# Graph network layers: edge attention, then three neighbour sums over nodes

A Trainium2 kernel in Tile, and a series of changes to it. Each change is traced through the code, then its result is given.

`chunked` cuts the 100000 edges into `NCK` = 53 chunks of `CK` = 15 tiles of 128 edges, and `general` serves inputs that do not fit that form. In the stages s2, s3 and s4, `neighbours` has Pool gather the source rows of each tile into a rotating `g` slot. PE multiplies each tile by a one-hot matrix that Vector built one chunk ahead (for chunk 0, at its start), and accumulates a chunk in one `sum` bank. The dense work of earlier chunks waits in the list `work` and is popped at the ten tile positions in `between`, where PE, Activation, Vector and SP carry it out. Tile derives the semaphores and slot waits from the accesses, and each tag hands out its slots in the written order.

## The inputs

The reference program's inputs, by name, type and shape:

~~~text
x: float32 [6250, 256]
src: int32 [100000]
dst: int32 [100000]
L0_gnn_Wq: float32 [256, 256]
L0_gnn_bq: float32 [256]
L0_gnn_Wk: float32 [256, 256]
L0_gnn_bk: float32 [256]
L0_gnn_Wv: float32 [256, 256]
L0_gnn_bv: float32 [256]
L0_gnn_Wo: float32 [256, 256]
L0_gnn_bo: float32 [256]
L0_gnn_W1: float32 [256, 512]
L0_gnn_b1: float32 [512]
L0_gnn_W2: float32 [512, 256]
L0_gnn_b2: float32 [256]
L0_gnn_bn1_g: float32 [256]
L0_gnn_bn1_b: float32 [256]
L0_gnn_bn2_g: float32 [256]
L0_gnn_bn2_b: float32 [256]
L1_gnn_w1: float32 [256, 512]
L1_gnn_b1: float32 [512]
L1_gnn_eps1: float32 []
L1_gnn_w2: float32 [512, 512]
L1_gnn_b2: float32 [512]
L1_gnn_eps2: float32 []
L1_gnn_w3: float32 [512, 256]
L1_gnn_b3: float32 [256]
L1_gnn_eps3: float32 []
~~~

## The kernel

This version passes the check below. Parts that the changes do not touch are left out, as marked.

~~~python
import math
from contextlib import ExitStack
from functools import partial
from types import SimpleNamespace
import concourse.bass as bass
import concourse.tile as tile
from concourse import mybir
from concourse._compat import with_exitstack
FT = mybir.dt.float32
BF = mybir.dt.bfloat16
I32 = mybir.dt.int32
AF = mybir.ActivationFunctionType
OP = mybir.AluOpType
AX = mybir.AxisListType
EN = mybir.EngineType
PSUM = bass.MemoryType.PSUM
DRAM = bass.MemoryType.DRAM
P = 128
NN = 6250
NE = 100000
D = 256
H = 8
C = D // H
BIG = 3.0e38
FB = 125
NFB = 50
NCK = 53
CK = 15
CE = CK * P
STEP = 1891
BACK = 29
LASTW = 112
W0 = D + H
SPLIT = 112
DONE = [118 * c - 48 for c in range(NCK)]
PLAN = """
# ... lines 37 to 39 left out
product8:2 apart1:0 turn:3 node0:1 own_w0:1 hot_t0:1 add8:2 node1:1 product12:2 add9:2 node2:1
turned:3 node3:1 own_w1:1 own_s:0 at:1 hot0:0 add10:2 hot1:0 add11:2 add12:2 gathered0:1 add13:2
gathered1:1 add14:2 weight0:1 hot_t1:0 weight1:1 project0:3 weight2:1 weight3:1 project1:3 own_w2:1 exp_ps:1
total0:2 project2:3 total1:2 exp_g:1 product0:1 own_w3:1 project3:3 hot_b1:0
"""
NB = 49
NP = NB * P
LAST = NN - (NB - 1) * P
NT = 784
NEP = NT * P
PADKEY = NP
EP, ER = 112, 7
NCH = 16
UPC = 52
NU = NCH * UPC
NUK = 7
SLOTS = UPC * P
CLAMPED = "block numbers are clamped to the last block on the chip"
GROUPS = [range(g, min(g + 7, NB)) for g in range(0, NB, 7)]
@with_exitstack
def gnn_kernel(ctx: ExitStack, tc: tile.TileContext, a: dict, out: bass.AP):
    nc = tc.nc
    ctx.enter_context(nc.allow_non_contiguous_dma(reason="small loads of columns"))
    const = ctx.enter_context(tc.tile_pool(name="const", bufs=1))
    dram = ctx.enter_context(tc.tile_pool(name="dram", bufs=1, space=DRAM))
    iota = const.tile([P, P], FT, name="iota")
    nc.gpsimd.iota(iota, pattern=[[1, P]], base=0, channel_multiplier=0, allow_small_or_imprecise_dtypes=True)
    iota_p = const.tile([P, 1], FT, name="iota_p")
    nc.gpsimd.iota(iota_p, pattern=[[0, 1]], base=0, channel_multiplier=1, allow_small_or_imprecise_dtypes=True)
    ident = const.tile([P, P], FT, name="ident")
    nc.vector.tensor_scalar(ident, iota, iota_p, None, op0=OP.is_equal)
    ones = const.tile([P, P], FT, name="ones")
    nc.vector.memset(ones, 1.0)
    eps = const.tile([P, 1], FT, name="eps")
    nc.vector.memset(eps, 1e-5)
    def row(pool, name, ap, n):
        t = pool.tile([P, n], FT, name=name)
        nc.sync.dma_start(t, bass.AP(tensor=ap.tensor, offset=ap.offset, ap=[[0, P], [1, n]]))
        return t
    def column(pool, name, ap, n):
        t = pool.tile([P, n], FT, name=name)
        nc.sync.dma_start(t, ap.rearrange("(f p) -> p f", p=P))
        return t
    def weight(pool, name, aps):
        k = aps[0].shape[0] // P
        n = sum(ap.shape[1] for ap in aps)
        t = pool.tile([P, k, n], FT, name=name)
        at = 0
        for ap in aps:
            nc.scalar.dma_start(t[:, :, at : at + ap.shape[1]], ap.rearrange("(k p) n -> p k n", p=P))
            at += ap.shape[1]
        return t
    def halves(engine, to, of):
        for s in (slice(0, SPLIT), slice(SPLIT, FB)):
            engine.dma_start(to(s), of(s))
    def rows_of(ap, b, n=1):
        return ap[b * FB : (b + n) * FB, :].rearrange("(b p) d -> p b d", p=FB)
    def rsqrt(pool, name, var, n, rows=P):
        t = pool.tile([P, n], FT, name=name)
        nc.scalar.activation(t[:rows], var, AF.Sqrt, bias=eps[:rows])
        nc.vector.reciprocal(t[:rows], t[:rows])
        return t
    def layernorm(pool, xs, n):
        mv = pool.tile([P, n, 2], FT, name="ln_mv")
        for k in range(n):
            st = pool.tile([P, 6], FT, name="ln_st")
# ... lines 106 to 108 left out
        m = pool.tile([P, n], FT, name="ln_m")
        nc.vector.scalar_tensor_tensor(m[:FB], mv[:FB, :, 0], -1.0, r[:FB], op0=OP.mult, op1=OP.mult)
        return r, m
    src_t = const.tile([P, NUK * P], I32, name="src_t")
    loc_t = const.tile([P, NUK * P], FT, name="loc_t")
    fst_t = const.tile([P, NUK * P], FT, name="fst_t")
    nodes = const.tile([1, 56], I32, name="nodes")
    def by_chunk(t):
        return t[:, : NCK * CK].rearrange("p (c j) -> p c j", c=NCK)
    src_c, loc_c, lst_c = by_chunk(src_t), by_chunk(loc_t), by_chunk(fst_t)
    loc_d = dram.tile([NCK, CE], BF, name="loc_d")
    fst_d = dram.tile([NCK, CK, P], FT, name="fst_d")
    h_d = dram.tile([P, 2, NN], FT, name="h_d")
    vs_d = dram.tile([NN, W0], FT, name="vs_d")
    x1_d = dram.tile([NN, D], FT, name="x1_d")
    g0_d = dram.tile([NN, D], FT, name="g0_d")
    z_d = dram.tile([NN, 2 * D], FT, name="z_d")
    y_d = dram.tile([NN, D], FT, name="y_d")
    idx = tc.tile_pool(name="idx", bufs=1)
    cp = idx.__enter__()
    idx_ps = tc.tile_pool(name="idx_ps", bufs=1, space=PSUM)
    cps = idx_ps.__enter__()
    def edges(ap, at, rows, n, step=STEP):
        return bass.AP(tensor=ap.tensor, offset=ap.offset + at, ap=[[step, rows], [1, n]])
    def each(ap, at):
        return bass.AP(tensor=ap.tensor, offset=ap.offset + at, ap=[[STEP, 1], [STEP, NCK - 2]])
    def by_two(engine, to, of):
        for s in (slice(0, 48), slice(48, NCK)):
            engine.dma_start(to[s], of[s])
    src, dst = a["src"], a["dst"]
    srow = cp.tile([NCK, CE], I32, name="srow")
    nc.vector.memset(srow[:, :BACK], 0)
    krow = cp.tile([NCK, CE + 2], I32, name="krow")
    nc.vector.memset(krow[:, : BACK + 1], -1)
    nc.vector.memset(krow[:, CE + 1 :], PADKEY)
    at_n = cp.tile([NCK, 1], I32, name="at_n")
# ... lines 145 to 159 left out
    ahead = cp.tile([1, NCK], I32, name="ahead")
# ... lines 161 to 163 left out
    stop = cp.tile([1, 1], I32, name="stop")
    nc.sync.dma_start(stop, edges(dst, STEP * (NCK - 1), 1, 1))
    line = cp.tile([125, 801], I32, name="line")
# ... lines 167 to 170 left out
    kf = cp.tile([NCK, CE + 2], FT, name="kf")
    nc.vector.tensor_copy(kf, krow)
    sf = cp.tile([NCK, CE], FT, name="sf")
    nc.scalar.copy(sf, srow)
    base = cp.tile([NCK, 1], FT, name="base")
    nc.vector.tensor_copy(base, at_n)
    loc = cp.tile([NCK, CE], FT, name="loc")
    nc.vector.tensor_scalar(loc, kf[:, 1 : CE + 1], base, None, op0=OP.subtract)
    loc_h = cp.tile([NCK, CE], BF, name="loc_h")
    nc.scalar.copy(loc_h, loc)
    by_two(nc.sync, loc_d, loc_h)
    lst = cp.tile([NCK, CK, P], FT, name="lst")
# ... lines 183 to 186 left out
    fst = cp.tile([NCK, CK, P], FT, name="fst")
# ... lines 188 to 192 left out
    for of, to in ((sf, src_c), (loc, loc_c), (lst.rearrange("c j e -> c (j e)"), lst_c)):
        for j0, j1 in ((0, 8), (8, CK)):
            tp = cps.tile([P, 8, NCK], FT, name="idx_tp", bufs=2)
# ... lines 196 to 198 left out
    odd = cp.tile([P, 1], FT, name="odd")
    nc.vector.memset(odd, 0.0)
    fall = cp.tile([125, 800], FT, name="fall")
    nc.vector.tensor_tensor(fall, line[:, 1:], line[:, :800], op=OP.is_lt)
    nc.vector.tensor_reduce(odd[:125], fall, AX.X, OP.add)
    nodes_f = cp.tile([1, NCK + 1], FT, name="nodes_f")
    nc.vector.tensor_copy(nodes_f, nodes[:, : NCK + 1])
    ahead_f = cp.tile([1, NCK], FT, name="ahead_f")
    nc.vector.tensor_copy(ahead_f, ahead)
    bad = cp.tile([1, 3 * NCK + 2], FT, name="bad")
# ... lines 209 to 212 left out
    told = cp.tile([1, NCK], FT, name="told")
# ... lines 214 to 223 left out
    nbad = cp.tile([1, 1], FT, name="nbad")
    nc.vector.tensor_reduce(nbad, bad, AX.X, OP.add)
    nc.vector.tensor_tensor(odd[0:1], odd[0:1], nbad, op=OP.add)
    nodd = cps.tile([1, 1], FT, name="nodd")
    nc.tensor.matmul(nodd, odd, ones[:, 0:1], start=True, stop=True)
    odd_i = cp.tile([1, 1], I32, name="odd_i")
    nc.vector.tensor_copy(odd_i, nodd)
    with (
        tc.tile_pool(name="s0w", bufs=1) as wp,
        tc.tile_pool(name="s0", bufs=2) as sp,
        tc.tile_pool(name="s0_ps", bufs=2, space=PSUM) as pp,
    ):
        w_qk = weight(wp, "w_qk", [a["L0_gnn_Wq"], a["L0_gnn_Wk"]])
        w_v = weight(wp, "w_v", [a["L0_gnn_Wv"]])
        b_qk = wp.tile([P, 2 * D], FT, name="b_qk")
# ... lines 239 to 244 left out
        for b0 in range(0, NFB, 5):
            xg = sp.tile([P, 5, D], FT, name="xg")
            halves(nc.sync, lambda s: xg[s], lambda s: rows_of(a["x"], b0, 5)[s])
            r, m = layernorm(sp, [xg[:FB, k, :] for k in range(5)], 5)
            for k in range(5):
                b = b0 + k
                h0 = sp.tile([P, D], FT, name="h0")
                nc.scalar.activation(h0[:FB], xg[:FB, k, :], AF.Relu, bias=m[:FB, k : k + 1], scale=r[:FB, k : k + 1])
                tp = pp.tile([P, 2, FB], FT, name="tp")
                for f in range(2):
                    nc.tensor.transpose(tp[:, f, :], h0[:FB, f * P : (f + 1) * P], ident[:FB, :FB])
                hb = sp.tile([P, 2, FB], FT, name="hb", bufs=3)
                nc.scalar.copy(hb, tp)
                nc.scalar.dma_start(h_d[:, :, b * FB : (b + 1) * FB], hb)
                qk_ps = pp.tile([P, 2 * D], FT, name="qk_ps")
                v_ps = pp.tile([P, D], FT, name="v_ps", bufs=1)
# ... lines 261 to 264 left out
                qk = sp.tile([P, 2 * D], FT, name="qk")
                nc.vector.tensor_tensor(qk[:FB], qk_ps[:FB], b_qk[:FB], op=OP.add)
                vs = sp.tile([P, W0], FT, name="vs", bufs=3)
                nc.vector.tensor_tensor(vs[:FB, :D], v_ps[:FB], b_v[:FB], op=OP.add)
                qk2 = sp.tile([P, D], FT, name="qk2")
# ... lines 270 to 287 left out
def chunked(ctx, tc, a, out, t):
# ... lines 289 to 294 left out
    def first_nodes():
        got = {}
        def of(c, engine):
            if c in (0, NCK - 1):
                return 0 if c == 0 else NN - LASTW
            if c % 8 == 0 or c == 1:
                c0, c1 = c // 8 * 8, min(c // 8 * 8 + 8, NCK)
                if (engine, c) not in got:
                    _, regs = nc.values_load_multi_w_load_instructions(
                        t.nodes[0:1, c0:c1],
                        engines=[engine],
                        min_val=0,
                        max_val=NN - P,
                        skip_runtime_bounds_check_because="chunks whose rows go past the end take the general path",
                    )
                    got[engine, c] = True
                    got[engine] = regs
            return got[engine][c % 8]
        return of
    def ds(node, c):
        return bass.ds(node, sizes[c])
    def gather(to, table, c, j):
        nc.gpsimd.indirect_dma_start(
            out=to,
            out_offset=None,
            in_=table,
            in_offset=bass.IndirectOffsetOnAxis(ap=src_c[:, c, j : j + 1], axis=0),
        )
    def ruler(pool):
        t = pool.tile([P, 512], FT, name="ruler")
        nc.scalar.copy(t[:, :P], iota)
        nc.scalar.copy(t[:, P : P + 1], iota_p)
        return t[:, : P + 1], t[:, P + 8 :]
    def one_hot(pool, rule, c, **more):
        hot = pool.tile([P, CK, P], FT, name="hot", **more)
        nc.vector.tensor_tensor(
            hot,
            rule[:, None, :P].to_broadcast([P, CK, P]),
            loc_c[:, c, :][:, :, None].to_broadcast([P, CK, P]),
            op=OP.is_equal,
        )
        return hot
    def leaky(t):
        nc.vector.scalar_tensor_tensor(t, t, 0.2, t, op0=OP.mult, op1=OP.max)
    def by_head(ap):
        return bass.AP(tensor=ap.tensor, offset=ap.offset, ap=[[P, CK], [0, H], [1, P]])
    def heads(t):
        return t.rearrange("p (h c) -> p h c", h=H)
    l0 = tc.tile_pool(name="l0", bufs=1)
    wp = l0.__enter__()
    h_t = wp.tile([P, 2, NN], FT, name="h_t")
# ... lines 346 to 352 left out
    stats1 = wp.tile([P, 2, len(parts), 6], FT, name="stats1")
    stats2 = wp.tile([P, 2, len(parts), 6], FT, name="stats2")
    with (
        tc.tile_pool(name="att", bufs=2) as ap,
        tc.tile_pool(name="att_ps", bufs=2, space=PSUM) as pp,
        tc.tile_pool(name="att_rule", bufs=1, space=PSUM) as rp,
    ):
        rule, spare = ruler(rp)
        at_n = spare[:, : CK * 2 * H].rearrange("p (j h) -> p j h", j=CK)
        minus_p = ap.tile([P, 1], FT, name="minus_p", bufs=1)
# ... lines 363 to 367 left out
        def step(f):
            steps[f.__name__] = f
            return f
        def substep(name, f):
            steps[name] = f
        def load(c):
            s = SimpleNamespace(c=c, rows=sizes[c], R=slice(0, sizes[c]))
            s.g = ap.tile([P, CK, W0], FT, name="g", bufs=4)
            for j in range(CK):
                gather(s.g[:, j, :], vs_d, c, j)
            s.fst = ap.tile([CK * H, P], FT, name="fst", bufs=3)
            nc.sync.dma_start(s.fst, by_head(t.fst_d[c]))
            node = first(c, EN.SP)
            s.own = ap.tile([P, W0], FT, name="own", bufs=5)
            nc.sync.dma_start(s.own[s.R], vs_d[ds(node, c), :])
            s.h_own = ap.tile([P, 2, P], FT, name="h_own", bufs=6)
            nc.sync.dma_start(s.h_own[:, :, s.R], t.h_d[:, :, ds(node, c)])
            s.loc_r = ap.tile([P, CE], BF, name="loc_r")
            nc.sync.dma_start(s.loc_r, t.loc_d[c : c + 1, :].to_broadcast([P, CE]))
            s.hot = ap.tile([P, CK, P], FT, name="hot", bufs=3)
            s.hot_b = ap.tile([P, CK, P], BF, name="hot_b")
            s.hot_t = ap.tile([P, CE], BF, name="hot_t")
            s.top = ap.tile([P, CK, H + 1], FT, name="top", bufs=3)
            s.node = ap.tile([P, 2, H], FT, name="node", bufs=3)
            s.rest = ap.tile([P, 2, H], FT, name="rest", bufs=3)
# ... lines 393 to 402 left out
        def hot_b(s, q):
            nc.scalar.copy(s.hot_b[:, halves_of[q], :], s.hot[:, halves_of[q], :])
        def edges_of(q):
            return slice(halves_of[q].start * P, halves_of[q].stop * P)
        def apart(s, q):
            nc.scalar.activation(s.hot_t[:, edges_of(q)], s.loc_r[:, edges_of(q)], AF.Square, bias=minus_p)
        def hot_t(s, q):
            to = s.hot_t[:, edges_of(q)]
            nc.scalar.activation(to, to, AF.Relu, bias=1.0, scale=-1.0)
# ... lines 412 to 415 left out
        def s_e(s):
            s.s_e = ap.tile([P, CK, H], FT, name="s_e")
            nc.scalar.copy(s.s_e, s.g[:, :, D:])
        @step
        def flip(s):
            s.flip = pp.tile([P, P + CK * H], FT, name="flip", bufs=1)
            nc.tensor.transpose(s.flip[: CK * H, :P], s.s_e.rearrange("p j h -> p (j h)"), ident)
        @step
        def scan(s):
            s.up = ap.tile([CK * H, P], FT, name="up")
            nc.vector.tensor_tensor_scan(s.up, s.fst, s.flip[: CK * H, :P], -BIG, OP.add, OP.max)
        @step
        def back(s):
            nc.tensor.transpose(s.flip[:, P:], s.up, ident[: CK * H, : CK * H])
        @step
        def lasts(s):
            nc.scalar.copy(s.top[:, :, H], lst_c[:, s.c, :])
        @step
        def top(s):
# ... lines 435 to 440 left out
            s.top3 = ap.tile([P, CK, 3, H + 1], BF, name="top3")
        def third(of, rest, to, k):
            if k % 2 == 0:
                nc.scalar.copy(to(k // 2), of if k == 0 else rest)
            else:
                nc.vector.tensor_tensor(
                    rest if k == 1 else to(2), of if k == 1 else rest, to(k // 2), op=OP.subtract
                )
# ... lines 449 to 452 left out
        def most(s):
            s.most = pp.tile([P, CK, 3, H + 1], FT, name="most", bufs=1)
# ... lines 455 to 463 left out
        def own_s(s):
            nc.scalar.copy(s.node[s.R, 0, :], s.own[s.R, D:])
        @step
        def by_tile(s):
# ... lines 468 to 470 left out
            s.by_tile = ap.tile([P, CK, H], FT, name="by_tile")
# ... lines 472 to 475 left out
        def none(s):
            nc.vector.tensor_tensor(
                s.by_tile[s.R],
                s.by_tile[s.R],
                s.most[s.R, :, 1, H][:, :, None].to_broadcast([s.rows, CK, H]),
                op=OP.add,
            )
        @step
        def largest(s):
            s.top_s = s.node[s.R, 1, :]
            nc.vector.tensor_reduce(s.top_s, s.by_tile[s.R].rearrange("p j h -> p h j"), AX.X, OP.max)
        @step
        def with_own(s):
            nc.vector.tensor_tensor(s.top_s, s.top_s, s.own[s.R, D:], op=OP.max)
        @step
        def plus_own(s):
            nc.vector.tensor_tensor(s.top_s, s.top_s, s.own[s.R, D:], op=OP.add)
        @step
        def exponent(s):
            leaky(s.top_s)
            s.node3 = ap.tile([P, 3, 2, H], BF, name="node3")
        @step
        def own_w0(s):
            s.w_own = ap.tile([P, H], FT, name="w_own", bufs=3)
            nc.vector.tensor_scalar(s.w_own[s.R], s.own[s.R, D:], 2.0, None, op0=OP.mult)
        @step
        def own_w1(s):
            leaky(s.w_own[s.R])
        @step
        def own_w2(s):
            nc.vector.tensor_tensor(s.w_own[s.R], s.w_own[s.R], s.top_s, op=OP.subtract)
        @step
        def own_w3(s):
            nc.scalar.activation(s.w_own[s.R], s.w_own[s.R], AF.Exp)
        @step
        def at(s):
            s.at_ps = pp.tile([P, 2, 512], FT, name="at_ps", bufs=1)
# ... lines 513 to 530 left out
        def weight0(s):
            nc.vector.tensor_tensor(s.s_e, s.s_e, at_n[:, :, :H], op=OP.add)
        @step
        def weight1(s):
            leaky(s.s_e)
        @step
        def weight2(s):
            nc.vector.tensor_tensor(s.s_e, s.s_e, at_n[:, :, H:], op=OP.subtract)
        @step
        def weight3(s):
            nc.vector.tensor_scalar(s.s_e, s.s_e, 0.0, None, op0=OP.min)
        @step
        def exp_ps(s):
            s.w_e = s.at_e[:, :, :, 0, :H]
            for q, js in enumerate(halves_of):
                nc.scalar.activation(s.w_e[:, q, : js.stop - js.start], s.s_e[:, js, :], AF.Exp)
        @step
        def exp_g(s):
            nc.scalar.activation(s.g[:, :, D:], s.s_e, AF.Exp)
# ... lines 550 to 558 left out
        def add_up(s, j):
            if j == 0:
                s.acc = pp.tile([P, W0], FT, name="acc")
            nc.tensor.matmul(s.acc, s.hot[:, j, :], s.g[:, j, :], start=j == 0, stop=j == CK - 1)
# ... lines 563 to 569 left out
        def total0(s):
            s.total = ap.tile([P, H], FT, name="total")
            nc.vector.tensor_tensor(s.total[s.R], s.acc[s.R, D:], s.w_own[s.R], op=OP.add)
        @step
        def total1(s):
            nc.vector.reciprocal(s.total[s.R], s.total[s.R])
        @step
        def total2(s):
            nc.vector.tensor_tensor(s.w_own[s.R], s.w_own[s.R], s.total[s.R], op=OP.mult)
        def spread(s, w):
            return w[s.R, :, None].to_broadcast([s.rows, H, C])
        @step
        def own_v(s):
            v_own = heads(s.own[s.R, :D])
            nc.vector.tensor_tensor(v_own, v_own, spread(s, s.w_own), op=OP.mult)
        @step
        def att0(s):
            s.att = ap.tile([P, D], FT, name="att")
            nc.vector.tensor_tensor(heads(s.att[s.R]), heads(s.acc[s.R, :D]), spread(s, s.total), op=OP.mult)
        @step
        def att1(s):
            nc.vector.tensor_tensor(s.att[s.R], s.att[s.R], s.own[s.R, :D], op=OP.add)
        @step
        def turn(s):
            s.tp = pp.tile([P, 2, P], FT, name="dense", bufs=1)
            for f in range(2):
                nc.tensor.transpose(s.tp[:, f, s.R], s.att[s.R, f * P : (f + 1) * P], ident[s.R, s.R])
        @step
        def turned(s):
            s.att_t = ap.tile([P, 2, P], FT, name="att_t")
            nc.scalar.copy(s.att_t[:, :, s.R], s.tp[:, :, s.R])
        def project(s, i):
            f, k = divmod(i, 2)
            if i == 0:
                s.o_ps = pp.tile([P, 2, P], FT, name="dense", bufs=1)
            nc.tensor.matmul(
                s.o_ps[:, f, s.R], w_o[:, k, f * P : (f + 1) * P], s.att_t[:, k, s.R], start=k == 0, stop=k == 1
            )
# ... lines 608 to 621 left out
        def store_h(s):
            nc.scalar.copy(h_t[:, :, ds(first(s.c, EN.Activation), s.c)], s.h_own[:, :, s.R])
        @step
        def statistics(s):
            done = NN if s.c == NCK - 1 else DONE[s.c + 1]
            while todo and sum(parts[todo[0]]) <= done:
                n = todo.pop(0)
                c0, w = parts[n]
                for f in range(2):
                    nc.vector.bn_stats(stats1[:, f, n, :], h_t[:, f, c0 : c0 + w])
        plan = [(name, int(lag)) for name, _, lag in (w.partition(":") for w in PLAN.split())]
        assert len(plan) == len(steps) and {name for name, _ in plan} == set(steps)
        chunks = [load(0), load(1)]
        with tc.manual_schedule(engines={EN.PE, EN.DVE, EN.Activation}):
            for k in range(NCK + max(lag for _, lag in plan)):
                if 0 < k < NCK - 1:
                    chunks.append(load(k + 1))
                for name, lag in plan:
                    if 0 <= k - lag < NCK:
                        steps[name](chunks[k - lag])
    def batchnorm(name, stats):
        g = column(wp, name + "_g", a[f"L0_gnn_{name}_g"], 2)
        b = column(wp, name + "_b", a[f"L0_gnn_{name}_b"], 2)
        mv = wp.tile([P, 2, 2], FT, name=name + "_mv")
# ... lines 646 to 649 left out
        m = wp.tile([P, 2], FT, name=name + "_m")
# ... lines 651 to 654 left out
    with tc.tile_pool(name="s1b", bufs=2) as sp, tc.tile_pool(name="s1b_ps", bufs=4, space=PSUM) as pp:
        for n, (c0, w) in enumerate(parts):
# ... lines 657 to 659 left out
            hid = sp.tile([P, 4, 512], FT, name="hid")
            for f in range(4):
                ps = pp.tile([P, 512], FT, name="ps")
# ... lines 663 to 671 left out
            for f in range(2):
                ps = pp.tile([P, 512], FT, name="ps2")
# ... lines 674 to 681 left out
    with tc.tile_pool(name="s1c", bufs=2) as sp, tc.tile_pool(name="s1c_ps", bufs=4, space=PSUM) as pp:
        for b0 in range(0, NFB, 5):
            xg = sp.tile([P, 5, D], FT, name="xg", bufs=3)
            halves(nc.sync, lambda s: xg[s], lambda s: rows_of(a["x"], b0, 5)[s])
            for k in range(5):
                b = b0 + k
                hn = sp.tile([P, 2, FB], FT, name="hn")
                tp = pp.tile([P, D], FT, name="tp")
# ... lines 690 to 701 left out
            g0 = sp.tile([P, 5, D], FT, name="g0")
            for k in range(5):
                nc.scalar.activation(
                    g0[:FB, k, :], xg[:FB, k, :], AF.Relu, bias=m[:FB, k : k + 1], scale=r[:FB, k : k + 1]
                )
            halves(nc.scalar, lambda s: rows_of(g0_d, b0, 5)[s], lambda s: g0[s])
    l0.__exit__(None, None, None)
    wp = ctx.enter_context(tc.tile_pool(name="l1w", bufs=1))
    eps1 = wp.tile([P, 3], FT, name="eps1")
    for k in range(3):
        ap = a[f"L1_gnn_eps{k + 1}"]
        nc.sync.dma_start(eps1[:, k : k + 1], bass.AP(tensor=ap.tensor, offset=ap.offset, ap=[[0, P], [1, 1]]))
    nc.vector.tensor_scalar(eps1, eps1, 1.0, None, op0=OP.add)
    g_w1 = weight(wp, "g_w1", [a["L1_gnn_w1"]])
# ... lines 716 to 720 left out
    rule = ruler(ctx.enter_context(tc.tile_pool(name="l1_rule", bufs=1, space=PSUM)))[0]
    hots = []
    between = (2, 4, 5, 6, 7, 8, 10, 11, 12, 13)
    base = wp.tile([P, NCK, D], FT, name="base")
    def neighbours(pool, psum, table, c, n, bufs, hots, work):
        if c == 0:
            hots.append(one_hot(pool, rule, 0))
        hot = hots.pop()
        ps = psum.tile([P, n], FT, name="sum")
        for j in range(CK):
            g = pool.tile([P, n], FT, name="g", bufs=bufs)
            gather(g, table, c, j)
            nc.tensor.matmul(ps, hot[:, j, :], g, start=j == 0, stop=j == CK - 1)
            if j == 9 and c + 1 < NCK:
                hots.append(one_hot(pool, rule, c + 1))
            if j in between and work:
                work.pop(0)()
        return ps
    def own_rows(pool, table, c, n, node):
        t = pool.tile([P, n], FT, name="own", bufs=3)
        nc.sync.dma_start(t[: sizes[c]], table[ds(node, c), :])
        return t
    def flip_of(sp, pp, c, own, to):
        R = slice(0, sizes[c])
        def flip():
            n = to.shape[1]
            tp = pp.tile([P, n, P], FT, name="tp")
            for f in range(n):
                nc.tensor.transpose(tp[:, f, R], own[R, f * P : (f + 1) * P], ident[R, R])
            nc.scalar.copy(to[:, :, R], tp[:, :, R])
        return flip
    with tc.tile_pool(name="s2", bufs=2) as sp, tc.tile_pool(name="s2_ps", bufs=2, space=PSUM) as pp:
        first = first_nodes()
        work = []
        def layer12(cs, tt, nodes):
            n = sum(sizes[c] for c in cs)
            g1 = sp.tile([P, 4, 4 * P], FT, name="g1")
            tt_f = tt.rearrange("p f q n -> p f (q n)")
            def one(f):
                h_ps = pp.tile([P, 4 * P], FT, name="h_ps")
                for k in range(2):
                    nc.tensor.matmul(
                        h_ps[:, :n], g_w1[:, k, f * P : (f + 1) * P], tt_f[:, k, :n], start=k == 0, stop=k == 1
                    )
                nc.scalar.activation(g1[:, f, :n], h_ps[:, :n], AF.Relu, bias=g_b1[:, f : f + 1])
            def two(q):
                c, node = cs[q], nodes[q]
                R = slice(0, sizes[c])
                z_ps = pp.tile([P, 2 * D], FT, name="z_ps", bufs=1)
                for k in range(4):
                    nc.tensor.matmul(
                        z_ps[R], g1[:, k, q * P : q * P + sizes[c]], g_w2[:, k, :], start=k == 0, stop=k == 3
                    )
                z = sp.tile([P, 2 * D], FT, name="z")
                nc.vector.tensor_copy(z[R], z_ps[R])
                nc.sync.dma_start(z_d[ds(node, c), :], z[R])
            return [partial(one, f) for f in range(4)] + [partial(two, q) for q in range(len(cs))]
        for c0 in range(0, NCK, 4):
            cs = list(range(c0, min(c0 + 4, NCK)))
            tt = sp.tile([P, 2, 4, P], FT, name="tt")
            nodes = []
            for q, c in enumerate(cs):
                R = slice(0, sizes[c])
                nodes.append(first(c, EN.SP))
                own = own_rows(sp, g0_d, c, D, nodes[q])
                ps = neighbours(sp, pp, g0_d, c, D, 40, hots, work)
                nc.vector.scalar_tensor_tensor(own[R], own[R], eps1[R, 0:1], ps[R], op0=OP.mult, op1=OP.add)
                work.append(flip_of(sp, pp, c, own, tt[:, :, q]))
            work += layer12(cs, tt, nodes)
        for f in work:
            f()
    with tc.tile_pool(name="s3", bufs=2) as sp, tc.tile_pool(name="s3_ps", bufs=2, space=PSUM) as pp:
        first = first_nodes()
        work = []
        def layer3(c, tt, node):
            R = slice(0, sizes[c])
            def three():
                y_ps = pp.tile([P, D], FT, name="y_ps", bufs=1)
                for k in range(4):
                    nc.tensor.matmul(y_ps[R], tt[:, k, R], g_w3[:, k, :], start=k == 0, stop=k == 3)
                y = sp.tile([P, D], FT, name="y")
                nc.scalar.copy(y[R], y_ps[R])
                nc.sync.dma_start(y_d[ds(node, c), :], y[R])
                x1 = sp.tile([P, D], FT, name="x1")
                nc.sync.dma_start(x1[R], x1_d[ds(node, c), :])
                nc.vector.tensor_tensor(x1[R], x1[R], g_b3[R], op=OP.add)
                nc.vector.scalar_tensor_tensor(
                    base[R, c, :], y[R], eps1[R, 2:3], x1[R], op0=OP.mult, op1=OP.add
                )
            return three
        for c in range(NCK):
            R = slice(0, sizes[c])
            node = first(c, EN.SP)
            own = own_rows(sp, z_d, c, 2 * D, node)
            ps = neighbours(sp, pp, z_d, c, 2 * D, 24, hots, work)
            nc.vector.scalar_tensor_tensor(own[R], own[R], eps1[R, 1:2], ps[R], op0=OP.mult, op1=OP.add)
            nc.vector.tensor_tensor(own[R], own[R], g_b2[R], op=OP.add)
            nc.scalar.activation(own[R], own[R], AF.Relu)
            tt = sp.tile([P, 4, P], FT, name="tt")
            work += [flip_of(sp, pp, c, own, tt), layer3(c, tt, node)]
        for f in work:
            f()
    with tc.tile_pool(name="s4", bufs=2) as sp, tc.tile_pool(name="s4_ps", bufs=2, space=PSUM) as pp:
        first = first_nodes()
        for c in range(NCK):
            R = slice(0, sizes[c])
            ps = neighbours(sp, pp, y_d, c, D, 40, hots, [])
            o = sp.tile([P, D], FT, name="o", bufs=3)
            nc.vector.tensor_tensor(o[R], ps[R], base[R, c, :], op=OP.add)
            nc.sync.dma_start(out[ds(first(c, EN.SP), c), :], o[R])
@with_exitstack
def general(ctx, tc, a, out, t):
# ... lines 833 to 838 left out
    def flat(ap):
        return ap.rearrange("(p j) o -> p (j o)", p=EP)
    const = ctx.enter_context(tc.tile_pool(name="gconst", bufs=1))
    src_t, loc_t, fst_t = t.src_t, t.loc_t, t.fst_t
    blk_r = const.tile([1, NUK * P], I32, name="blk_r")
    blk_j = const.tile([1, UPC, NCH], I32, name="blk_j")
    loc_u = dram.tile([NUK * P, P], FT, name="loc_u")
    fst_u = dram.tile([NUK * P, P], FT, name="fst_u")
    edges = dram.tile([NT, 3 * P], FT, name="edges")
    with (
        tc.tile_pool(name="unit", bufs=1) as up,
        tc.tile_pool(name="unit2", bufs=2) as up2,
        tc.tile_pool(name="unit_ps", bufs=1, space=PSUM) as ups,
    ):
        si = up.tile([EP, ER * P], I32, name="si")
        nc.sync.dma_start(si, flat(src_a[0:NEP, :]))
        ki = up.tile([EP, ER * P], I32, name="ki")
        nc.scalar.dma_start(ki, flat(dst_a[1 : NEP + 1, :]))
        pi = up.tile([EP, ER * P], I32, name="pi")
        nc.sync.dma_start(pi, flat(dst_a[0:NEP, :]))
        eg = up.tile([EP, ER, 3, P], FT, name="eg")
        def tiles(t):
            return t.rearrange("p (r e) -> p r e", r=ER)
# ... lines 862 to 865 left out
        kf = up.tile([EP, ER * P], FT, name="kf")
        nc.vector.tensor_copy(kf, ki)
        cnt = up.tile([P, NB], FT, name="cnt")
        nc.vector.memset(cnt, 0.0)
        junk = up.tile([EP, ER * P], FT, name="junk")
# ... lines 871 to 874 left out
        begin_ps = ups.tile([P, NB], FT, name="begin_ps")
        nc.tensor.matmul(begin_ps, ones, cnt, start=True, stop=True)
        begin = up.tile([P, NB + 1], FT, name="begin")
        nc.vector.tensor_copy(begin[:, :NB], begin_ps)
        nc.vector.memset(begin[:, NB:], float(NE))
        lo_i = up.tile([P, NB + 1], I32, name="lo_i")
        nc.vector.tensor_copy(lo_i, begin)
        hi_i = up.tile([P, NB + 1], I32, name="hi_i")
# ... lines 883 to 885 left out
        lo = up.tile([P, NB], FT, name="lo")
        nc.vector.tensor_copy(lo, lo_i[:, :NB])
        hi = up.tile([P, NB], FT, name="hi")
        nc.vector.tensor_copy(hi, hi_i[:, 1:])
        some = up.tile([P, NB], FT, name="some")
        nc.vector.tensor_tensor(some, begin[:, 1:], begin[:, :NB], op=OP.is_gt)
        num = up.tile([P, NB], FT, name="num")
        nc.vector.tensor_tensor(num, hi, lo, op=OP.subtract)
        nc.vector.tensor_tensor(num, num, some, op=OP.mult)
        zero = up.tile([P, NB], FT, name="zero")
        nc.vector.memset(zero, 0.0)
        uend = up.tile([P, NB], FT, name="uend")
        nc.vector.tensor_tensor_scan(uend, num, zero, 0.0, OP.add, OP.add)
        shift = up.tile([P, NB], FT, name="shift")
        nc.vector.tensor_tensor(shift, lo, uend, op=OP.subtract)
        nc.vector.tensor_tensor(shift, shift, num, op=OP.add)
        u_col = up.tile([P, NUK], FT, name="u_col")
# ... lines 903 to 905 left out
        sel = up.tile([P, NUK, NB], FT, name="sel")
        u_b = u_col[:, :, None].to_broadcast([P, NUK, NB])
        nc.vector.tensor_tensor(sel, uend[:, None, :].to_broadcast([P, NUK, NB]), u_b, op=OP.is_le)
        blk = up.tile([P, NUK], FT, name="blk")
# ... lines 910 to 917 left out
        til = up.tile([P, NUK], FT, name="til")
        nc.vector.tensor_reduce(til, sel, AX.X, OP.add)
        nc.vector.tensor_tensor(til, til, u_col, op=OP.add)
        real = up.tile([P, NUK], FT, name="real")
# ... lines 922 to 924 left out
        til_i = up.tile([P, NUK], I32, name="til_i")
        nc.vector.tensor_scalar(til_i, til, float(NT - 1), None, op0=OP.add)
        nc.vector.tensor_scalar(blk, blk, float(NB - 1), None, op0=OP.min)
        off = up.tile([P, NUK], FT, name="off")
        nc.vector.tensor_scalar(off, blk, float(P), None, op0=OP.mult)
        for k in range(NUK):
            g = up2.tile([P, 3, P], FT, name="eg_u")
# ... lines 932 to 941 left out
            tp = ups.tile([P, 3, P], FT, name="tp", bufs=2)
# ... lines 943 to 947 left out
            bp = ups.tile([1, P], FT, name="bp", bufs=2)
            nc.tensor.transpose(bp, blk[:, k : k + 1], ident)
            nc.vector.tensor_copy(blk_r[:, s], bp)
        nc.vector.tensor_copy(blk_j, blk_r[:, :NU].rearrange("p (c j) -> p j c", c=NCH))
    def load_blocks(engine, ap):
        _, got = nc.values_load_multi_w_load_instructions(
            ap, engines=[engine], min_val=0, max_val=NB - 1, skip_runtime_bounds_check_because=CLAMPED
        )
        return got
    def rsqrt(pool, name, var, n):
        t = pool.tile([P, n], FT, name=name)
        nc.scalar.activation(t, var, AF.Sqrt, bias=eps)
        nc.vector.reciprocal(t, t)
        return t
    def layernorm(pool, xs, n):
        mv = pool.tile([P, n, 2], FT, name="ln_mv")
        for k in range(n):
            st = pool.tile([P, 6], FT, name="ln_st")
# ... lines 966 to 968 left out
        m = pool.tile([P, n], FT, name="ln_m")
        nc.vector.scalar_tensor_tensor(m, mv[:, :, 0], -1.0, r, op0=OP.mult, op1=OP.mult)
        return r, m
    def rows_of(ap, group):
        return ap[group[0] * P : (group[-1] + 1) * P, :].rearrange("(b p) d -> p b d", p=P)
# ... lines 974 to 981 left out
    v_d = dram.tile([NP, D], FT, name="v_d")
    s_d = dram.tile([NP, H], FT, name="s_d")
    x1_d = dram.tile([NP, D], FT, name="x1_d")
    g0_d = dram.tile([NP, D], FT, name="g0_d")
    g1_d = dram.tile([NP, 2 * D], FT, name="g1_d")
    y_d = dram.tile([NP, D], FT, name="y_d")
    l0 = tc.tile_pool(name="l0", bufs=1)
    l0p = l0.__enter__()
    h_t = l0p.tile([P, 2, NP], FT, name="h_t")
    s_sb = l0p.tile([P, NB, H], FT, name="s_sb")
    with (
        tc.tile_pool(name="s0w", bufs=1) as wp,
        tc.tile_pool(name="s0", bufs=2) as sp,
        tc.tile_pool(name="s0_ps", bufs=2, space=PSUM) as pp,
    ):
        w_qk = weight(wp, "w_qk", [a["L0_gnn_Wq"], a["L0_gnn_Wk"]])
        w_v = weight(wp, "w_v", [a["L0_gnn_Wv"]])
        b_qk = wp.tile([P, 2 * D], FT, name="b_qk")
# ... lines 1000 to 1005 left out
        for group in GROUPS:
            xg = sp.tile([P, 7, D], FT, name="xg")
            load_x(xg, group)
            r, m = layernorm(sp, [xg[:, k, :] for k in range(len(group))], len(group))
            for k, i in enumerate(group):
                cols = slice(i * P, (i + 1) * P)
                h0 = sp.tile([P, D], FT, name="h0")
                nc.scalar.activation(h0, xg[:, k, :], AF.Relu, bias=m[:, k : k + 1], scale=r[:, k : k + 1])
                tp = pp.tile([P, 2, P], FT, name="tp")
# ... lines 1015 to 1017 left out
                qk_ps = pp.tile([P, 2 * D], FT, name="qk_ps")
                v_ps = pp.tile([P, D], FT, name="v_ps")
# ... lines 1020 to 1023 left out
                qk = sp.tile([P, 2 * D], FT, name="qk")
                nc.vector.tensor_tensor(qk, qk_ps, b_qk, op=OP.add)
                v = sp.tile([P, D], FT, name="v")
                nc.vector.tensor_tensor(v, v_ps, b_v, op=OP.add)
                nc.sync.dma_start(v_d[cols, :], v)
                qk2 = sp.tile([P, D], FT, name="qk2")
# ... lines 1030 to 1033 left out
    big = tc.tile_pool(name="big", bufs=1)
    bigp = big.__enter__()
    with tc.tile_pool(name="p0", bufs=1) as p0, tc.tile_pool(name="p0_ps", bufs=2, space=PSUM) as pp:
        e_src = p0.tile([P, SLOTS], FT, name="e_src")
        aux = p0.tile([P, SLOTS], FT, name="aux")
        two = bigp.tile([P, 2, SLOTS], FT, name="two", tag="two")
        e_dst, e_max = two[:, 0, :], two[:, 1, :]
        loc_rows = loc_u[0:NU, :].rearrange("(c j) e -> j c e", c=NCH)
        with tc.tile_pool(name="p0g", bufs=2) as gp:
            for j4 in range(UPC // 4):
                src_ps = pp.tile([P, 4, P], FT, name="src_ps")
                dst_ps = pp.tile([P, 4, P], FT, name="dst_ps")
                for q in range(4):
                    j = j4 * 4 + q
                    sg = gp.tile([P, NCH, H], FT, name="sg", bufs=3)
# ... lines 1049 to 1057 left out
                    ed_ps = pp.tile([P, NCH, H], FT, name="ed_ps")
                    for half in range(2):
                        c8 = half * 8
                        hot = gp.tile([P, 8, P], FT, name="hot")
# ... lines 1062 to 1072 left out
                    ed = gp.tile([P, NCH * H], FT, name="ed")
# ... lines 1074 to 1092 left out
        def leaky(t):
            nc.vector.scalar_tensor_tensor(t, t, 0.2, t, op0=OP.mult, op1=OP.max)
# ... lines 1095 to 1105 left out
        w_e = bigp.tile([P, NU, 2 * H], FT, name="w_e", tag="two")
        w_v4 = w_e.rearrange("p (c j) k -> p c j k", c=NCH)
        fst_v = fst_t[:, :NU].rearrange("p (c j) -> p c j", c=NCH)
        for j in range(UPC):
            cols = slice(j * P, (j + 1) * P)
            wt = pp.tile([P, 2, NCH, H], FT, name="src_ps")
# ... lines 1112 to 1117 left out
    def aggregate(table, acc, n, width, weights=None):
        with (
            tc.tile_pool(name="agg", bufs=3) as gp,
            tc.tile_pool(name="agg_ps", bufs=4, space=PSUM) as pp,
        ):
            for u in range(NU):
                if u % 8 == 0:
                    blocks = load_blocks(EN.DVE, blk_r[0:1, u : u + 8])
                g = gp.tile([P, n], FT, name="g", bufs=6)
# ... lines 1127 to 1132 left out
                hot = gp.tile([P, P], FT, name="hot")
                nc.vector.tensor_scalar(hot, iota, loc_t[:, u : u + 1], None, op0=OP.is_equal)
                if weights is not None:
                    msg = gp.tile([P, width], FT, name="msg")
# ... lines 1137 to 1144 left out
                ps = pp.tile([P, width], FT, name="ps")
# ... lines 1146 to 1148 left out
    att = tc.tile_pool(name="att", bufs=1, side="right")
    attp = att.__enter__()
    acc_a = attp.tile([P, NB, D + 2 * H], FT, name="acc_a")
# ... lines 1152 to 1154 left out
    l0w = tc.tile_pool(name="l0w", bufs=1)
# ... lines 1156 to 1163 left out
    def blocks_of(c0, w):
        return [(i, i * P - c0, min(P, NN - i * P)) for i in range(c0 // P, -(-(c0 + w) // P))]
    def batchnorm(name, stats):
        g = column(wp, name + "_g", a[f"L0_gnn_{name}_g"], 2)
        b = column(wp, name + "_b", a[f"L0_gnn_{name}_b"], 2)
        mv = wp.tile([P, 2, 2], FT, name=name + "_mv")
# ... lines 1170 to 1173 left out
        m = wp.tile([P, 2], FT, name=name + "_m")
# ... lines 1175 to 1177 left out
    stats1 = wp.tile([P, 2, len(chunks), 6], FT, name="stats1")
    stats2 = wp.tile([P, 2, len(chunks), 6], FT, name="stats2")
    with tc.tile_pool(name="s1a", bufs=3) as sp, tc.tile_pool(name="s1a_ps", bufs=2, space=PSUM) as pp:
        tot = sp.tile([P, NB, H], FT, name="tot", bufs=1)
        own = sp.tile([P, NB, H], FT, name="own", bufs=1)
        lone = sp.tile([P, NB, H], FT, name="lone", bufs=1)
# ... lines 1184 to 1189 left out
        for n, (c0, w) in enumerate(chunks):
            att_t = sp.tile([P, 2, 512], FT, name="att_t", bufs=2)
            for i, at, rows in blocks_of(c0, w):
                v = sp.tile([P, D], FT, name="v")
                nc.sync.dma_start(v, v_d[i * P : (i + 1) * P, :])
                def heads(t):
                    return t.rearrange("p (h c) -> p h c", h=H)
                self_v = sp.tile([P, D], FT, name="self_v")
# ... lines 1198 to 1200 left out
                att_n = sp.tile([P, D], FT, name="att_n")
# ... lines 1202 to 1208 left out
                tp = pp.tile([P, 2, P], FT, name="tp")
# ... lines 1210 to 1212 left out
            for f in range(2):
                ps = pp.tile([P, 512], FT, name="ps")
# ... lines 1215 to 1222 left out
    acc_pool = ctx.enter_context(tc.tile_pool(name="acc", bufs=1, side="right"))
    acc = acc_pool.tile([P, NB, 2 * D], FT, name="acc")
    eps1 = const.tile([P, 3], FT, name="eps1")
# ... lines 1226 to 1230 left out
    with tc.tile_pool(name="s1b", bufs=2) as sp, tc.tile_pool(name="s1b_ps", bufs=3, space=PSUM) as pp:
        for n, (c0, w) in enumerate(chunks):
# ... lines 1233 to 1235 left out
            hid = sp.tile([P, 4, 512], FT, name="hid")
            for f in range(4):
                ps = pp.tile([P, 512], FT, name="ps")
# ... lines 1239 to 1247 left out
            for f in range(2):
                ps = pp.tile([P, 512], FT, name="ps2")
# ... lines 1250 to 1257 left out
    with tc.tile_pool(name="s1c", bufs=2) as sp, tc.tile_pool(name="s1c_ps", bufs=3, space=PSUM) as pp:
        for group in GROUPS:
            xg = sp.tile([P, 7, D], FT, name="xg")
            load_x(xg, group)
            for k, i in enumerate(group):
                rows = min(P, NN - i * P)
                hn = sp.tile([P, 2, P], FT, name="hn")
                tp = pp.tile([P, D], FT, name="tp")
# ... lines 1266 to 1277 left out
            for k, i in enumerate(group):
                g0 = sp.tile([P, D], FT, name="g0", bufs=4)
# ... lines 1280 to 1284 left out
    wp = ctx.enter_context(tc.tile_pool(name="l1w", bufs=1))
# ... lines 1286 to 1292 left out
    with tc.tile_pool(name="s2", bufs=3) as sp, tc.tile_pool(name="s2_ps", bufs=3, space=PSUM) as pp:
        for i in range(NB):
            tp = pp.tile([P, 2, P], FT, name="tp")
            for f in range(2):
                nc.tensor.transpose(tp[:, f, :], acc[:, i, f * P : (f + 1) * P], ident)
            tt = sp.tile([P, 2, P], FT, name="tt")
            nc.scalar.copy(tt, tp)
            ps = pp.tile([P, 2 * D], FT, name="ps")
            for f in range(2):
                nc.tensor.matmul(ps, tt[:, f, :], g_w1[:, f, :], start=f == 0, stop=f == 1)
            g1 = sp.tile([P, 2 * D], FT, name="g1")
# ... lines 1304 to 1308 left out
    with tc.tile_pool(name="s3", bufs=2) as sp, tc.tile_pool(name="s3_ps", bufs=2, space=PSUM) as pp:
        for b0 in range(0, NB, 4):
            nb = min(4, NB - b0)
            tt = sp.tile([P, 4, 4, P], FT, name="tt")
            for q in range(nb):
                tp = pp.tile([P, 4, P], FT, name="tp")
# ... lines 1315 to 1317 left out
            g2 = sp.tile([P, 4, 4, P], FT, name="g2")
            for f in range(4):
                ps = pp.tile([P, 4, P], FT, name="ps")
# ... lines 1321 to 1329 left out
            for q in range(nb):
                i = b0 + q
                y_ps = pp.tile([P, D], FT, name="y_ps")
                for k in range(4):
                    nc.tensor.matmul(y_ps, g2[:, k, q, :], g_w3[:, k, :], start=k == 0, stop=k == 3)
                y = sp.tile([P, D], FT, name="y")
                nc.scalar.copy(y, y_ps)
                nc.sync.dma_start(y_d[i * P : (i + 1) * P, :], y)
                x1 = sp.tile([P, D], FT, name="x1", bufs=4)
# ... lines 1339 to 1351 left out
def segment_scan(tc, pool, psum, ident):
    nc = tc.nc
    def carry_in(starts, last, back):
        one = slice(0, 1)
        least = pool.tile([P, 1], FT, name="least", bufs=2)
        nc.vector.tensor_reduce(least, starts, AX.X, OP.min)
        val = pool.tile([P, 1], FT, name="val", bufs=2)
        nc.vector.tensor_copy(val, last)
        tp = psum.tile([1, 2, P], FT, name="ed_ps")
        nc.tensor.transpose(tp[:, 0, :], least, ident)
        nc.tensor.transpose(tp[:, 1, :], val, ident)
        rows = pool.tile([1, 2, H, NCH], FT, name="rows", bufs=2)
# ... lines 1364 to 1367 left out
        got = pool.tile([1, H, NCH], FT, name="got", bufs=2)
# ... lines 1369 to 1376 left out
        hand = pool.tile([1, NCH, H], FT, name="hand", bufs=2)
# ... lines 1378 to 1381 left out
        cp = psum.tile([P, 1], FT, name="ed_ps")
        nc.tensor.transpose(cp, hand.rearrange("o c h -> o (c h)"), ident[0:1, 0:1])
        carry = pool.tile([P, 1], FT, name="carry", bufs=2)
# ... lines 1385 to 1387 left out
def edge_lists(tc, dram, a):
    nc = tc.nc
    src_a = dram.tile([NEP, 1], I32, name="src_a")
    dst_a = dram.tile([NEP + 1, 1], I32, name="dst_a")
    with tc.tile_pool(name="lists", bufs=1) as sp:
        npad = NEP - NE
        padk = sp.tile([1, npad], I32, name="padk")
        nc.vector.memset(padk, PADKEY)
        pads = sp.tile([1, npad], I32, name="pads")
        nc.vector.memset(pads, 0)
        before = sp.tile([1, 1], I32, name="before")
# ... lines 1399 to 1406 left out
def counting_sort(tc, dram, src_a, dst_a, iota, iota_p, ident):
    nc = tc.nc
    NK = NB + 1
    src_b = dram.tile([NEP, 1], I32, name="src_b")
    dst_b = dram.tile([NEP, 1], I32, name="dst_b")
    with (
        tc.tile_pool(name="sort1", bufs=1) as sp,
        tc.tile_pool(name="sort_ps", bufs=1, space=PSUM) as pp,
    ):
        count = sp.tile([NK, P], FT, name="count")
        nc.vector.memset(count, 0.0)
        early = sp.tile([P, P], FT, name="early")
        nc.vector.tensor_scalar(early, iota, iota_p, None, op0=OP.is_lt)
        under = sp.tile([NK, NK], FT, name="under")
        nc.vector.tensor_scalar(under, iota[:NK, :NK], iota_p[:NK], None, op0=OP.is_gt)
        def one_hot(k):
            part = sp.tile([P, 2], I32, name="part")
            nc.vector.tensor_scalar(part[:, 0:1], k, 7, None, op0=OP.arith_shift_right)
            nc.vector.tensor_scalar(part[:, 1:2], k, P - 1, None, op0=OP.bitwise_and)
            part_f = sp.tile([P, 2], FT, name="part_f")
            nc.vector.tensor_copy(part_f, part)
            high = sp.tile([P, NK], FT, name="high")
            nc.vector.tensor_scalar(high, iota[:, :NK], part_f[:, 0:1], None, op0=OP.is_equal)
            low = sp.tile([P, P], FT, name="low")
            nc.vector.tensor_scalar(low, iota, part_f[:, 1:2], None, op0=OP.is_equal)
            return high, low
        def add_counts(high, low):
            ps = pp.tile([NK, P], FT, name="count_ps")
            nc.tensor.matmul(ps, high, low, start=True, stop=True)
            nc.vector.tensor_tensor(count, count, ps, op=OP.add)
        keys = dst_a[1 : NEP + 1, :]
        with tc.For_i(0, NEP, P) as at:
            k = sp.tile([P, 1], I32, name="k")
            nc.sync.dma_start(k, keys[bass.ds(at, P), :])
            add_counts(*one_hot(k))
        total = sp.tile([NK, 1], FT, name="total")
        nc.vector.tensor_reduce(total, count, AX.X, OP.add)
        base = pp.tile([NK, 1], FT, name="base")
        nc.tensor.matmul(base, under, total, start=True, stop=True)
        base_s = sp.tile([NK, 1], FT, name="base_s")
        nc.vector.tensor_copy(base_s, base)
        zero = sp.tile([NK, P], FT, name="zero")
        nc.vector.memset(zero, 0.0)
        upto = sp.tile([NK, P], FT, name="upto")
        nc.vector.tensor_tensor_scan(upto, count, zero, 0.0, OP.add, OP.add)
        nc.vector.scalar_tensor_tensor(count, upto, base_s, count, op0=OP.add, op1=OP.subtract)
        with tc.For_i(0, NEP, P) as at:
            k = sp.tile([P, 1], I32, name="k")
            nc.sync.dma_start(k, keys[bass.ds(at, P), :])
            s = sp.tile([P, 1], I32, name="s")
            nc.scalar.dma_start(s, src_a[bass.ds(at, P), :])
            high, low = one_hot(k)
            k_f = sp.tile([P, 1], FT, name="k_f")
            nc.vector.tensor_copy(k_f, k)
            k_row = pp.tile([P, P], FT, name="k_row")
            nc.tensor.transpose(k_row, k_f.to_broadcast([P, P]), ident)
            same = sp.tile([P, P], FT, name="same")
            nc.vector.tensor_scalar(same, k_row, k_f, None, op0=OP.is_equal)
            nc.vector.tensor_tensor(same, same, early, op=OP.mult)
            high_t = pp.tile([NK, P], FT, name="high_t")
            nc.tensor.transpose(high_t, high, ident)
            high_s = sp.tile([NK, P], FT, name="high_s")
            nc.vector.tensor_copy(high_s, high_t)
            next_ps = pp.tile([P, P], FT, name="next_ps")
            nc.tensor.matmul(next_ps, high_s, count, start=True, stop=True)
            place = sp.tile([P, P], FT, name="place")
            nc.vector.tensor_tensor(place, low, next_ps, op=OP.mult)
            nc.vector.tensor_tensor(place, place, same, op=OP.add)
            pos = sp.tile([P, 1], FT, name="pos")
            nc.vector.tensor_reduce(pos, place, AX.X, OP.add)
            pos_i = sp.tile([P, 1], I32, name="pos_i")
# ... lines 1478 to 1492 left out
_INS = ["x", "src", "dst"]
# ... lines 1494 to 1496 left out
def kernel(**inputs):
# ... lines 1498 to 1502 left out
    for name in _INS:
        v = np.ascontiguousarray(inputs[name])
        arrays[f"in_{name}_dram"] = v
        aps[name] = nc.dram_tensor(
            f"in_{name}_dram", v.shape, mybir.dt.from_np(v.dtype), kind="ExternalInput"
        ).ap()
    out = nc.dram_tensor("out_0_dram", (NN, D), FT, kind="ExternalOutput").ap()
# ... lines 1510 to 1514 left out
~~~

## The check

Each version is built for the chip and then run in the instruction-level simulator with its race detector on. The run must end, and the outputs must be finite and agree with the reference within bounds. A version can fail by a data race (a PSUM bank conflict among them), a semaphore race, a deadlock, NaN or inf, wrong values, a read of memory that it has not written, or a refusal by the build. The simulator fills memory that was never written with NaN and refuses most reads of bytes that still belong to an earlier tile. Tile gives a tile its slot at its first write; tiles of one tag take their slots in the order in which the code first writes them, while other ready work may be reordered; a deadlock over slots is found when the kernel is built.

## Change 1, to the kernel above

~~~diff
--- before.py
+++ after.py
@@ -27,6 +27,7 @@
 NCK = 53
 CK = 15
 CE = CK * P
+FAR = {EN.Activation: range(3, NCK - 1, 4), EN.SP: range(5, NCK - 1, 4)}
 STEP = 1891
 BACK = 29
 LASTW = 112
@@ -722,14 +723,56 @@
     hots = []
     between = (2, 4, 5, 6, 7, 8, 10, 11, 12, 13)
     base = wp.tile([P, NCK, D], FT, name="base")
-    def neighbours(pool, psum, table, c, n, bufs, hots, work):
+    far_src = {}
+    for engine, cs in FAR.items():
+        t_src = wp.tile([1, len(cs), P], I32, name=f"far_src_{engine.name}")
+        ap = a["src"]
+        nc.sync.dma_start(
+            t_src,
+            bass.AP(
+                tensor=ap.tensor,
+                offset=ap.offset + cs[0] * STEP - BACK + (CK - 1) * P,
+                ap=[[NE, 1], [STEP * cs.step, len(cs)], [1, P]],
+            ),
+        )
+        far_src[engine] = t_src
+    def far_rows(engine, pool, table, n):
+        done = {}
+        queue = {EN.Activation: nc.scalar, EN.SP: nc.sync}[engine]
+        def steps():
+            for k, c in enumerate(FAR[engine]):
+                while c - 4 > at[0]:
+                    yield
+                t_rows = pool.tile([P, n], FT, name=f"far_{engine.name}")
+                done[c] = t_rows
+                for e in range(P):
+                    if e % 8 == 0:
+                        _, regs = nc.values_load_multi_w_load_instructions(
+                            far_src[engine][0:1, k, e : e + 8],
+                            engines=[engine],
+                            min_val=0,
+                            max_val=NN - 1,
+                            skip_runtime_bounds_check_because="sources are nodes",
+                            bass_reorder=False,
+                        )
+                    queue.dma_start(t_rows[e : e + 1, :], table[bass.ds(regs[e % 8], 1), :])
+                    yield
+        at = [-1]
+        return done, at, steps()
+    def neighbours(pool, psum, table, c, n, bufs, hots, work, far):
         if c == 0:
             hots.append(one_hot(pool, rule, 0))
         hot = hots.pop()
         ps = psum.tile([P, n], FT, name="sum")
         for j in range(CK):
-            g = pool.tile([P, n], FT, name="g", bufs=bufs)
-            gather(g, table, c, j)
+            for done, at, steps in far:
+                at[0] = c
+                for _ in range(2 if j % 3 else 3):
+                    next(steps, None)
+            g = next((done.pop(c) for done, _, _ in far if j == CK - 1 and c in done), None)
+            if g is None:
+                g = pool.tile([P, n], FT, name="g", bufs=bufs)
+                gather(g, table, c, j)
             nc.tensor.matmul(ps, hot[:, j, :], g, start=j == 0, stop=j == CK - 1)
             if j == 9 and c + 1 < NCK:
                 hots.append(one_hot(pool, rule, c + 1))
@@ -749,8 +792,13 @@
                 nc.tensor.transpose(tp[:, f, R], own[R, f * P : (f + 1) * P], ident[R, R])
             nc.scalar.copy(to[:, :, R], tp[:, :, R])
         return flip
-    with tc.tile_pool(name="s2", bufs=2) as sp, tc.tile_pool(name="s2_ps", bufs=2, space=PSUM) as pp:
+    with (
+        tc.tile_pool(name="s2", bufs=2) as sp,
+        tc.tile_pool(name="s2_ps", bufs=2, space=PSUM) as pp,
+        tc.manual_schedule(engines=set(FAR)),
+    ):
         first = first_nodes()
+        far = [far_rows(engine, sp, g0_d, D) for engine in FAR]
         work = []
         def layer12(cs, tt, nodes):
             n = sum(sizes[c] for c in cs)
@@ -783,14 +831,19 @@
                 R = slice(0, sizes[c])
                 nodes.append(first(c, EN.SP))
                 own = own_rows(sp, g0_d, c, D, nodes[q])
-                ps = neighbours(sp, pp, g0_d, c, D, 40, hots, work)
+                ps = neighbours(sp, pp, g0_d, c, D, 40, hots, work, far)
                 nc.vector.scalar_tensor_tensor(own[R], own[R], eps1[R, 0:1], ps[R], op0=OP.mult, op1=OP.add)
                 work.append(flip_of(sp, pp, c, own, tt[:, :, q]))
             work += layer12(cs, tt, nodes)
         for f in work:
             f()
-    with tc.tile_pool(name="s3", bufs=2) as sp, tc.tile_pool(name="s3_ps", bufs=2, space=PSUM) as pp:
+    with (
+        tc.tile_pool(name="s3", bufs=2) as sp,
+        tc.tile_pool(name="s3_ps", bufs=2, space=PSUM) as pp,
+        tc.manual_schedule(engines=set(FAR)),
+    ):
         first = first_nodes()
+        far = [far_rows(engine, sp, z_d, 2 * D) for engine in FAR]
         work = []
         def layer3(c, tt, node):
             R = slice(0, sizes[c])
@@ -812,7 +865,7 @@
             R = slice(0, sizes[c])
             node = first(c, EN.SP)
             own = own_rows(sp, z_d, c, 2 * D, node)
-            ps = neighbours(sp, pp, z_d, c, 2 * D, 24, hots, work)
+            ps = neighbours(sp, pp, z_d, c, 2 * D, 24, hots, work, far)
             nc.vector.scalar_tensor_tensor(own[R], own[R], eps1[R, 1:2], ps[R], op0=OP.mult, op1=OP.add)
             nc.vector.tensor_tensor(own[R], own[R], g_b2[R], op=OP.add)
             nc.scalar.activation(own[R], own[R], AF.Relu)
@@ -820,11 +873,16 @@
             work += [flip_of(sp, pp, c, own, tt), layer3(c, tt, node)]
         for f in work:
             f()
-    with tc.tile_pool(name="s4", bufs=2) as sp, tc.tile_pool(name="s4_ps", bufs=2, space=PSUM) as pp:
+    with (
+        tc.tile_pool(name="s4", bufs=2) as sp,
+        tc.tile_pool(name="s4_ps", bufs=2, space=PSUM) as pp,
+        tc.manual_schedule(engines=set(FAR)),
+    ):
         first = first_nodes()
+        far = [far_rows(engine, sp, y_d, D) for engine in FAR]
         for c in range(NCK):
             R = slice(0, sizes[c])
-            ps = neighbours(sp, pp, y_d, c, D, 40, hots, [])
+            ps = neighbours(sp, pp, y_d, c, D, 40, hots, [], far)
             o = sp.tile([P, D], FT, name="o", bufs=3)
             nc.vector.tensor_tensor(o[R], ps[R], base[R, c, :], op=OP.add)
             nc.sync.dma_start(out[ds(first(c, EN.SP), c), :], o[R])
~~~

For the chunks in `FAR`, the last edge tile is fetched in s2, s3 and s4 by 128 single-row DMAs on the Activation and SP queues, under `manual_schedule`, instead of by `gather`. Two things are to be checked: whether every row of `t_rows` is issued before the matmul at `j == CK - 1` reads it, and whether no wait in either queue's fixed order depends on work queued behind it.

Each `neighbours` call advances a generator `2 if j % 3 else 3` times per tile, 5*3 + 10*2 = 35 steps a chunk, ahead of that tile's matmul. On SP a tile begins at j = 0 of chunk c - 4 and issues row 128 at step 23 of chunk c - 1. On Activation the tile for chunk 3 begins in chunk 0 and ends at step 105 + 23, in chunk 3 at j = 9. The tile for 7 then gets 12 rows there, 105 more, and its last 11 by j = 4 of chunk 7. The tile for 11 has 24 + 105 steps before chunk 11, and later ones 140. All rows precede the read at j = 14.

Each `far_{engine.name}` tag has two slots. The tile for c is first written no earlier than chunk c - 4 and displaces the tile for c - 8, whose matmul ended chunk c - 8. `own` has three slots: `flip` of chunk c is popped at j = 2 of chunk c + 1, and the slot is wanted in c + 3. Stores and copies wait on results written before them. Every wait on both queues points backward.

Verdict: it passes the check.

Result: the version passed the check.

## Change 2, on top of change 1

~~~diff
--- before.py
+++ after.py
@@ -765,14 +765,8 @@
         hot = hots.pop()
         ps = psum.tile([P, n], FT, name="sum")
         for j in range(CK):
-            for done, at, steps in far:
-                at[0] = c
-                for _ in range(2 if j % 3 else 3):
-                    next(steps, None)
-            g = next((done.pop(c) for done, _, _ in far if j == CK - 1 and c in done), None)
-            if g is None:
-                g = pool.tile([P, n], FT, name="g", bufs=bufs)
-                gather(g, table, c, j)
+            g = pool.tile([P, n], FT, name="g", bufs=bufs)
+            gather(g, table, c, j)
             nc.tensor.matmul(ps, hot[:, j, :], g, start=j == 0, stop=j == CK - 1)
             if j == 9 and c + 1 < NCK:
                 hots.append(one_hot(pool, rule, c + 1))
~~~

In `neighbours`, every edge tile is again fetched by `gather`, and the `far` argument is no longer used, while `far_src`, the `far_rows` calls and the `manual_schedule` blocks stay. Two things are to be checked: whether Activation and SP, held to the written order in s2, s3 and s4, never wait on work queued behind them, and whether the never-advanced generators and never-read `far_src` tiles leave the build valid.

In s2, apart from register loads of node numbers, SP's written order per chunk is the `own` load and, in the chunk after a group of four, `z_d` stores at j = 8, 10, 11 and 12. Activation has the copy of `flip` at j = 2 and the four Relus at j = 4 to 7. At most 9 entries wait in `work` against 10 positions, so `flip` of chunk c runs in c + 1 and its `own` slot is wanted in c + 3. In s3 the Relu of `own` ends chunk c, and the copies, the `y_d` store and the `x1` load come at j = 2 and 4 of c + 1. In s4 SP stores `o` after the Vector add. Each item waits only on items written earlier.

`far_rows` ends with `return done, at, steps()`, and a generator body runs only under `next`, which no longer occurs. No row tile, register load or row DMA of `far_rows` is traced. The two `far_src_...` tiles have separate tags in `wp`, 6656 and 6144 bytes, and each is written once from the input `src`. Nothing reads them and nothing reads unwritten bytes.

Verdict: it passes the check.

Result: the version passed the check.

## Change 3, on top of change 1

~~~diff
--- before.py
+++ after.py
@@ -725,7 +725,7 @@
     base = wp.tile([P, NCK, D], FT, name="base")
     far_src = {}
     for engine, cs in FAR.items():
-        t_src = wp.tile([1, len(cs), P], I32, name=f"far_src_{engine.name}")
+        t_src = wp.tile([1, len(cs), P], I32, name="far_src")
         ap = a["src"]
         nc.sync.dma_start(
             t_src,
@@ -743,7 +743,7 @@
             for k, c in enumerate(FAR[engine]):
                 while c - 4 > at[0]:
                     yield
-                t_rows = pool.tile([P, n], FT, name=f"far_{engine.name}")
+                t_rows = pool.tile([P, n], FT, name="far")
                 done[c] = t_rows
                 for e in range(P):
                     if e % 8 == 0:
~~~

The per-engine tile names are replaced by shared ones, so both index tiles are named `far_src` in `wp`, and both engines' row tiles are named `far` in the stage pool. Two things are to be checked: whether the second `far_src` can get a slot while the first still has reads to come, and whether two `far` slots serve both engines' tiles without a circular wait under `manual_schedule`.

`wp` has bufs=1, so the tag `far_src` has one slot. Activation's tile is written first and is read by its loads in s2, s3 and s4, the last ones for chunk 51 of s4. SP's tile can be written only after those. SP's first load from it stands at j = 0 of chunk 1 in s2, and `manual_schedule` keeps it ahead of the `own` load of chunk 2.

That `own` never arrives, so the `sum` of chunk 2 is never read. In chunk 3 at j = 2 Activation meets the copy of `flip` for chunk 2 and stops with 105 + 7 = 112 rows issued. The matmul at j = 14 lacks 16 rows, so chunk 3 holds its `hot` and the second `sum` slot, and chunk 4 gets no `sum`. Activation's later `far_src` loads lie behind that copy, so the slot is never released and the circle closes.

The two `far` slots play no part in this circle: the tiles for chunks 3 and 5 come first and there is one for each, and Activation stops before the first row of the tile for chunk 7, which would want the slot of chunk 3's tile.

Verdict: it deadlocks.

Result: the version deadlocked.

~~~text
DeadlockException: Deadlock detected!
Tile far_src_63974 (needed by I-63975, InstDMACopy from kernel.py::730) is waiting for a slot of tag 'far_src' (without tag= or offset=, a tile's tag is its name) of pool 'l1w' (bufs=1); all of that tag's slots are held by far_src_63972.
Tile hot_65343 (needed by I-65344, InstTensorTensor from kernel.py::331) is waiting for a slot of tag 'hot' (without tag= or offset=, a tile's tag is its name) of pool 's2' (bufs=2); all of that tag's slots are held by hot_64722, hot_65031.
Tile sum_65132 (needed by I-65143, InstMatmult from kernel.py::776) is waiting for a slot of tag 'sum' (without tag= or offset=, a tile's tag is its name) of pool 's2_ps' (bufs=2); all of that tag's slots are held by sum_64517, sum_64825.
[cut]
~~~
